# A change to a kernel

A Trainium2 kernel in raw Bass. Each change is traced through the code before it is run; then its result is given, and at the end why.

## The inputs

From the reference program:

~~~python
kernel_name = 'mk_gnn_ffn_d1_gnn_r32_c3d6ba'
~~~

The reference program's inputs, by name, type and shape:

~~~text
x: float32 [3125, 256]
src: int32 [53125]
dst: int32 [53125]
edge_attr_64: float32 [53125, 64]
node_vec1: float32 [3125, 1]
L0_gnn_W_self: float32 [256, 256]
L0_gnn_W_func: float32 [256, 256]
L0_gnn_W_att: float32 [1, 576]
L0_ffn_router_w: float32 [8, 256]
L0_ffn_w1: float32 [8, 682, 256]
L0_ffn_w2: float32 [8, 256, 682]
L0_ffn_w3: float32 [8, 682, 256]
~~~

## The kernel

This version passes the check below. Parts that the changes do not touch are left out, as marked.

~~~python
from contextlib import ExitStack
import concourse.bass as bass
from concourse import mybir
P = 128
N, C, EDGES, EF = 3125, 256, 53125, 64
E, H = 8, 682
TILES = -(-N // P)
NP = TILES * P
G = 512
KG = G // P
LOADS = 8
GROUPS = -(-EDGES // (LOADS * G)) * LOADS
RING = 4
PAIRS = GROUPS * TILES
PAD_DST = TILES * P
AHEAD = 12
BATCH = 4
BC = BATCH * KG
WIN = 40
# ... lines 20 to 26 stand in the diff
PARTS = ((0, 16), (16, 40), (40, 72), (72, GROUPS))
PART_AT = (0, 0, 9, 20)
COPY_AT = (0, 7, 18, 29)
PART_LOADS = [(a // W_GROUPS, b // W_GROUPS) for a, b in PARTS]
VECTORS_AT = {**{n + 2: n for n in range(10, 23)}, 30: 23, 31: 24, 32: 25}
X_LOADS = ((0, 1), (1, 2), (3, 4), (7, 6), (13, 6), (19, 6))
BLOCKS = [(a, min(G, NP - a)) for a in range(0, NP, G)]
ZR = C + 2
TR = C + E
X_SLOTS = TILES * C // (KG * ZR)
KC = C // P
HC = [(a, min(P, H - a)) for a in range(0, H, P)]
NH = len(HC)
HA = 3 * P
HB = H - HA
REST = HC[-1][1]
HALF_P = P // 2
HPAD = NH * P
W1_AT, W3_AT, W2_AT = 0, KC * H, 2 * KC * H
WE = W2_AT + NH * C
RAW = 3
PIECES = ((0, 2 * WE // 3), (2 * WE // 3, WE))
CHUNKS = [(i * WE // 8, (i + 1) * WE // 8) for i in range(8)]
SLOTS = (2 * N + E * (P - 1)) // P
DUMP = NP
OUT_ROWS = NP + P
NODE_RING = AHEAD // BATCH
SUM_LAG = 4
# ... lines 55 to 65 stand in the diff
CHUNK = 3
CHUNKS_OF = [-(-2 * (hi - lo) // CHUNK) for lo, hi in ROUTES]
CELLS = E * TILES
HALF_CELLS = CELLS // 2
HALF_ID = 1600
LATE = max(H + 2 * HPAD + 2 * C + C, KC * NP)
EPS = 1e-5
MASKED = -1e30
NO_MAX = -1e26
assert GROUPS <= P and PAIRS % LOADS == 0 and AHEAD % BATCH == 0 and GROUPS % BATCH == 0
assert HALF_CELLS <= P and NP <= 2 * HALF_ID and HALF_ID <= 2048
assert SLOTS % RING == 0 and GROUPS % 2 == 0 and SETTLED % BATCH == 0
def build(nc, x, src, src_batch, dst, dst_by_edge, dst_ends, mark_rows, wt, w_func, w_func_t, w_self_t, att_nodes, att_edge,
          router, experts, out):
    fp32, i32, fp16, fp32r = mybir.dt.float32, mybir.dt.int32, mybir.dt.float16, mybir.dt.float32r
    ALU, ACT, AX = mybir.AluOpType, mybir.ActivationFunctionType, mybir.AxisListType
    ztab = nc.dram_tensor("ztab", [NP, ZR], fp32, kind="Internal").ap()
    marks_tab = nc.dram_tensor("marks_tab", [2, QE + 2, P], fp32, kind="Internal").ap()
    ttab = nc.dram_tensor("ttab", [NP, TR], fp32, kind="Internal").ap()
    with ExitStack() as ctx:
        def sb(name, shape, dt=fp32):
            return ctx.enter_context(nc.sbuf_tensor(name, shape, dt))
        def sem(name):
            return ctx.enter_context(nc.semaphore(name))
        with nc.sbuf_tensor("early", [P, 5, WE], fp32) as early:
            pass
        split_w = sb("split_w", [P, 4 * WE], fp32r)
        operands = sb("operands", [P, WE], fp32r)
        W = sb("W", [P, RAW, WE])
        acc = sb("acc", [P, (TILES + 1) * ZR])
        late = sb("late", [P, LATE])
# ... lines 97 to 141 left out
        zg, o = carve(ef, 0, [AHEAD * KG, ZR])
# ... lines 143 to 146 left out
        src_here, o = carve(ef, o, [AHEAD // BATCH, BC], i32)
# ... lines 148 to 150 left out
        e_ring, o = carve(ef, o, [AHEAD * KG + 2])
# ... lines 152 to 154 left out
        prob, o = carve(ef, o, [AHEAD * KG])
        prob_neg, o = carve(ef, o, [AHEAD * KG])
# ... lines 157 to 187 left out
        assert o <= AHEAD * KG * ZR
        st6, o = carve(ef, AHEAD * KG * ZR, [NODE_RING, 6])
# ... lines 190 to 201 left out
        assert o <= AHEAD * KG * ZR + TILES * ZR
# ... lines 203 to 327 left out
        batch_src_in = [sem(f"batch_src_in{k}") for k in range(AHEAD // BATCH)]
        stream_over = sem("stream_over")
# ... lines 330 to 385 left out
        with ExitStack() as way:
            def way_sem(name):
                return way.enter_context(nc.semaphore(name))
            z_gathered = [way_sem(f"z_gathered{k}") for k in range(AHEAD)]
# ... lines 390 to 400 left out
            top_ready = way_sem("top_ready")
# ... lines 402 to 408 left out
            sums_added = way_sem("sums_added")
            next_added = way_sem("next_added")
            run_marks_in = [way_sem(f"run_marks_in{k}") for k in range(AHEAD // BATCH)]
        with ExitStack() as way:
# ... lines 413 to 422 left out
            plus_s2 = way_sem("plus_s2")
# ... lines 424 to 435 left out
        def run(eng, total, ring, peel, stages):
            def turn(r, k):
                for lag, stage in stages:
                    q, kk = divmod(k - lag, ring)
                    t = r * ring + (k - lag)
                    if isinstance(t, int) and not 0 <= t < total:
                        continue
                    stage(t, kk, r + q)
            rounds, rest = divmod(total, ring)
            for r in range(peel):
                for k in range(ring):
                    turn(r, k)
            if peel < rounds:
                with eng.Fori(peel, rounds) as r:
                    for k in range(ring):
                        turn(r, k)
            for k in range(rest + max(lag for lag, _ in stages)):
                turn(rounds + k // ring, k % ring)
        def at_least(t, n):
            return not isinstance(t, int) or t >= n
# ... lines 456 to 472 left out
        def split(e, part, piece):
            a, b = PIECES[piece]
            return split_w[:, bass.ds((e % 2) * (2 * WE) + (part * WE + a), b - a)]
# ... lines 476 to 478 left out
        def split_lo(eng, v, e, piece):
            eng.wait_ge(hi_split, 2 * e + (1 + piece))
            if not isinstance(e, int):
# ... lines 482 to 489 left out
        def chunk(b, i):
            lo, hi = ROUTES[b]
            n = hi - lo
            return [(q, lo + q % n, (chunk_no(b, i) % ROUTE_RING) * CHUNK + q % CHUNK)
                    for q in range(i * CHUNK, min((i + 1) * CHUNK, 2 * n))]
        def early_route(t):
            for b, (lo, hi) in enumerate(ROUTES[:-1]):
                i = t - BATCH * (hi - 1)
# ... lines 498 to 504 left out
        def once(eng, value):
            return value if isinstance(value, int) else eng.snap(value)
# ... lines 507 to 513 left out
        def batch(k, r):
            return r * (AHEAD // BATCH) + k // BATCH
        def pair_no(k, r):
            return r * (AHEAD // 2) + k // 2
        def tiled(stage):
            def at_group(t, k, r):
                if t == LAST_AT:
                    stage(TILES - 1, (TILES - 1) % NODE_RING, (TILES - 1) // NODE_RING)
                j = r * NODE_RING + k // BATCH
                if k % BATCH or j >= TILES - 1:
                    return
                stage(j, k // BATCH, r)
            return at_group
# ... lines 527 to 535 left out
        def _(sp):
# ... lines 537 to 554 left out
            for k in range(AHEAD // BATCH):
# ... lines 556 to 585 left out
            def gates_store():
                early = ROUTES[-1][0]
                gates_out = ttab[:, C:TR].rearrange("(t p) e -> p t e", p=P)
                sp.wait_ge(gates_ready, len(ROUTES) - 1)
                sp.dma_start(gates_out[:, 0:early, :], gates[:, 0:early, :]).then_inc(gates_stored, 16)
                sp.wait_ge(gates_ready, len(ROUTES))
# ... lines 592 to 594 left out
            def node_load(j, k, r):
                if at_least(j, NODE_RING):
                    sp.wait_ge(xhn_ready, j - NODE_RING + 1)
                    sp.wait_ge(idle_ready, j - NODE_RING + 1)
                    sp.wait_ge(hs_psum, j - NODE_RING + 1)
                sp.dma_start(x_in[:, k, :], x[cols(j, P), :]).then_inc(x_loaded[k], 16)
                sp.dma_start(hn_in[:, k, :], ztab[cols(j, P), 0:C]).then_inc(x_loaded[k], 16)
                sp.dma_start(hnT_in[:, k, :].rearrange("p (c n) -> p c n", n=P), hnT[:, :, cols(j, P)]).then_inc(x_loaded[k], 16)
            def in_order():
                def src_load(t, k, r):
                    if k % BATCH:
                        return
                    if at_least(t, AHEAD):
                        for i in range(BATCH):
                            sp.wait_ge(z_gathered[k + i], 16 * KG * r)
                        src_of(k // BATCH, batch(k, r))
                    if isinstance(t, int) and t == AHEAD - BATCH:
                        later_vectors(2 * W_RING)
                    if isinstance(t, int) and t in EXPERTS_AFTER:
                        if t == EXPERTS_AFTER[0]:
                            sp.wait_ge(vec_used, W_LOADS)
                        expert_load(EXPERTS_AFTER.index(t))
                def vectors_later(t, k, r):
                    if isinstance(t, int) and t in VECTORS_AT:
                        vectors_load(VECTORS_AT[t])
                def marks_load(t, k, r):
                    if k % BATCH:
                        return
                    b = batch(k, r)
                    slot = k // BATCH
                    if at_least(t, AHEAD):
                        sp.wait_ge(runs_ready, b - AHEAD // BATCH + 1)
                    for i, (of, lo) in enumerate(((0, 0), (0, 1), (1, 2), (1, 1))):
# ... lines 628 to 636 stand in the diff
            def general():
                later_vectors(W_LOADS)
                sp.wait_ge(edge_score_ready, len(PARTS))
                def load(n, k, r):
                    g = group(n)
                    if at_least(n, LOADS):
                        sp.wait_ge(load_gathered[k], 16 * KG * r)
                    sp.dma_start(src_in[:, k, :], src[bass.ds(g, 1), :, :].rearrange("g p k -> p (g k)"))\
                        .then_inc(src_dst_loaded[k], 16)
                    if at_least(n, LOADS):
                        sp.wait_ge(masked, n - LOADS + 1)
                    sp.dma_start(dst_in[:, k * G:(k + 1) * G], dst[bass.ds(g, 1), :].to_broadcast([P, G]))\
                        .then_inc(src_dst_loaded[k], 16)
                def loaded(n, k, r):
                    sp.wait_ge(src_dst_loaded[k], 32 * (r + 1))
                    sp.sem_inc(dst_here_now, 1)
                run(sp, PAIRS, LOADS, 2, [(0, load), (2, loaded)])
                sp.wait_ge(stream_over, 1)
                run(sp, TILES, NODE_RING, TILES // NODE_RING, [(0, node_load)])
                for e in range(RAW):
                    expert_load(e)
                gates_store()
            branch(sp, in_order, general)
            sp.wait_ge(logit_ready, TILES)
            for k in range(NODE_RING):
                sp.wait_ge(both_stored[k], 32 * uses(k))
            sp.sem_inc(finish_over, 1)
            for e in range(RAW):
                sp.wait_ge(experts_in[e], 16)
                sp.sem_inc(raw_in, 1)
# ... lines 667 to 676 left out
        def _(pool):
# ... lines 678 to 695 left out
            def in_order():
                pool.wait_ge(z_stored, 16 * len(BLOCKS))
                def gather(t, k, r):
                    pool.wait_ge(batch_src_in[k // BATCH], 16 * (r + 1))
                    if isinstance(t, int) and t == X_SLOTS:
                        pool.wait_ge(early_free, 1)
                        pool.wait_ge(marks_stored, 16 * 6)
                    if at_least(t, AHEAD):
                        pool.wait_ge(sums_psum, t - AHEAD + 1)
# ... lines 705 to 711 left out
                run(pool, GROUPS, AHEAD, GROUPS // AHEAD, [(0, gather)])
            def general():
# ... lines 714 to 729 left out
                run(pool, PAIRS, LOADS, 2, [(0, gather), (1, add_s1)])
# ... lines 731 to 755 left out
            def second_expert(t, k, r):
                if isinstance(t, int) and t == RING - 1:
# ... lines 758 to 760 left out
            run(pool, SLOTS, RING, SLOTS // RING, [(0, gather_rows), (4, add), (0, second_expert), (2, lo_piece)])
        @block.scalar
        def _(act):
# ... lines 764 to 794 left out
            def scores_copy(part):
                n = PARTS[part][1] - PARTS[part][0]
                act.wait_ge(vec_used, PART_LOADS[part][1])
                if part:
                    act.wait_ge(w_back, part)
# ... lines 800 to 804 left out
            def share_of(j, k, r):
# ... lines 806 to 810 left out
            def aggT_copy(j, k, r):
# ... lines 812 to 815 left out
            def idle_of(j, k, r):
# ... lines 817 to 822 left out
            def std2(j, k, r):
# ... lines 824 to 826 left out
            def hn_second(j, k, r):
# ... lines 828 to 833 left out
            def hn2T_copy(j, k, r):
# ... lines 835 to 838 left out
            def x2_store(j, k, r):
                act.wait_ge(x2_ready, j + 1)
                act.dma_start(out[cols(j, P), :], x2[:, k, :]).then_inc(both_stored[k], 16)
            def hn2_store(j, k, r):
                act.wait_ge(hn2_ready, j + 1)
                act.dma_start(ttab[cols(j, P), 0:C], hn[:, k, :]).then_inc(both_stored[k], 16)
            def exp_of(b):
                n = ROUTES[b][1] - ROUTES[b][0]
# ... lines 847 to 857 left out
            def in_order():
                def later_scores(t, k, r):
                    for part in range(1, len(PARTS)):
                        if isinstance(t, int) and t == COPY_AT[part]:
                            scores_copy(part)
                def route(t, k, r):
                    b, i = early_route(t)
                    if i == 1:
                        exp_of(b)
                def back_copy(t, k, r):
                    if k % BATCH:
                        return
                    act.wait_ge(runs_back, batch(k, r) + 1)
                    if at_least(t, BATCH):
                        act.wait_ge(top_ready, batch(k, r))
                    nc.scalar.activation(back_sb, ps[4][:, 0:2 * BC], ACT.Copy).then_inc(back_ready, 1)
                def exps(t, k, r):
                    if k % BATCH:
                        return
                    act.wait_ge(below_ready, batch(k, r) + 1)
                    nc.scalar.activation(prob[:, k * KG:k * KG + BC], below, ACT.Exp).then_inc(prob_ready, 1)
                    act.wait_ge(prob_ready, batch(k, r) + 1)
                    nc.scalar.activation(prob_neg[:, k * KG:k * KG + BC], prob[:, k * KG:k * KG + BC], ACT.Copy,
                                         scale=-1.0).then_inc(neg_ready, 1)
                def distance(t, k, r):
                    for c in range(BY_ACT):
                        last = nc.scalar.activation(dist[:, k % 2, c * P:(c + 1) * P], iota_row[:, :], ACT.Abs,
                                                    bias=dst_at[:, cols(t * KG + c, 1)], scale=-1.0)
                    last.then_inc(dist_ready, 1)
                def spread(t, k, r):
                    act.wait_ge(neg_ready, batch(k, r) + 1)
                    act.wait_ge(dist_ready, t + 1)
                    if at_least(t, 3):
                        act.wait_ge(sums_psum, t - 2)
                    for c in range(BY_ACT):
                        at = k * KG + c
# ... lines 894 to 905 stand in the diff
                split_hi(act, 0)
                second_hi()
                keep_tokens()
            def general():
                for part in range(1, len(PARTS)):
                    scores_copy(part)
                def q_copy(s, k, r):
                    if at_least(s, RING):
                        act.wait_ge(scores_psum, s - RING + 1)
                    act.wait_ge(q_of_load, s + 1)
                    nc.scalar.activation(q_step[:, k, :], q[:, cols(s % LOADS, KG)], ACT.Copy).then_inc(q_ready, 1)
                def exps(s, k, r):
                    b = k % 2
                    act.wait_ge(bias_ready, s + 1)
                    if at_least(s, 2):
                        act.wait_ge(probn_ready, s - 1)
                    nc.scalar.activation(e_hi[:, b, :], score[:, b, :], ACT.Exp, bias=bias[:, b, 0:1],
                                         scale=1.0).then_inc(exps_done, 1)
                    nc.scalar.activation(e_lo[:, b, :], score[:, b, :], ACT.Exp, bias=bias[:, b, 1:2],
                                         scale=SLOPE).then_inc(exps_done, 1)
                    if at_least(s, RING):
                        act.wait_ge(acc_done, s - RING + 1)
                    nc.scalar.activation(corr[:, k:k + 1], bias[:, b, 2:3], ACT.Exp).then_inc(exps_done, 1)
                def probT_copy(s, k, r):
                    act.wait_ge(probT_psum, s + 1)
                    if at_least(s, 2):
                        act.wait_ge(sum_psum, s - 1)
                    nc.scalar.activation(probT[:, k % 2, :], ps[2 + k % 2][:, 0:G], ACT.Copy)\
                        .then_inc(probT_ready, 1)
                run(act, PAIRS, RING, 2, [(0, q_copy), (2, exps), (3, probT_copy)])
                run(act, TILES, NODE_RING, TILES // NODE_RING, [(0, share_of), (1, aggT_copy), (0, idle_of), (3, std2), (3, x2_store),
                                                   (4, hn_second), (4, hn2_store), (5, hn2T_copy)])
                for b in range(len(ROUTES)):
# ... lines 939 to 945 left out
            def hi_parts(t, k, r):
                if isinstance(t, int) and t < 2:
                    return
                if isinstance(t, int) and t == 2:
# ... lines 950 to 977 left out
            run(act, SLOTS, RING, 1, [(0, hi_parts), (1, silu_first), (2, hidT_copy), (0, xT_copy), (1, silu_second)])
        @block.tensor
        def _(pe):
# ... lines 981 to 1030 left out
            def scores_of(n):
                part = [b > n for a, b in PART_LOADS].index(True)
                first, end = PARTS[part]
                if n == PART_LOADS[part][0] and part:
                    pe.wait_ge(edge_score_ready, part)
# ... lines 1036 to 1041 left out
            def scores_back(part):
                n = PARTS[part][1] - PARTS[part][0]
                pe.wait_ge(w_copied, part + 1)
# ... lines 1045 to 1059 left out
            def node_parts(j, k, r):
# ... lines 1061 to 1070 left out
            def hn2_T(j, k, r):
# ... lines 1072 to 1075 left out
            def logits_of(j, k, r):
# ... lines 1077 to 1084 left out
            def route_rest(first):
                for b in range(first, len(ROUTES)):
# ... lines 1087 to 1094 left out
            def rank_of(b):
                lo, hi = ROUTES[b]
                n = hi - lo
                ranks = ps[5][:, RANK_AT:RANK_AT + n * E].rearrange("p (e t) -> p e t", t=n)
                if b:
                    pe.wait_ge(choice_ready, 3 * b)
                pe.wait_ge(choice_ready, 3 * b + 1)
                mm(ranks, ones[:, 0:P], seen.unsqueeze(2).to_broadcast([P, E, n]), start=True, stop=False)
                mm(ranks, not_after[:, :], both[:, :, 0:n], start=False, stop=False)
                pe.wait_ge(choice_ready, 3 * b + 2)
                last = mm(ranks, ones[:, 0:P], prefix[:, :, 0:n], start=False, stop=True)
                if b == len(ROUTES) - 1:
                    totals = ps[5][:, RANK_AT + RB * E:RANK_AT + (RB + 1) * E]
                    mm(totals, ones[:, 0:P], seen, start=True, stop=False)
                    last = mm(totals, ones[:, 0:P], prefix[:, :, n - 1], start=False, stop=True)
                last.then_inc(rank_psum, 1)
            def tokens_of(b, i):
                pe.wait_ge(onehot_ready, chunk_no(b, i) + 1)
                for q, j, at in chunk(b, i):
                    last = mm(ps[1][0:HALF_CELLS, 0:2 * P], hot_cell[:, at, :], hot_row[:, at, :], start=(b == 0 and q == 0),
                              stop=(b == len(ROUTES) - 1 and q == 2 * (ROUTES[b][1] - ROUTES[b][0]) - 1))
                last.then_inc(token_psum, 1)
            def slots_of():
                pe.wait_ge(pick_ready, 2)
                for h in range(2):
                    last = mm(ps[2][:, 0:SLOTS], kept[0:HALF_CELLS, h, :], pick[0:HALF_CELLS, h, :], start=(h == 0),
                              stop=(h == 1))
                last.then_inc(token_psum, 1)
            def in_order():
                def route(t, k, r):
                    b, i = early_route(t)
# ... lines 1126 to 1132 stand in the diff
                def later_scores(t, k, r):
                    for part in range(1, len(PARTS)):
                        if isinstance(t, int) and 0 <= t - PART_AT[part] < PART_LOADS[part][1] - PART_LOADS[part][0]:
                            scores_of(PART_LOADS[part][0] + t - PART_AT[part])
                        if isinstance(t, int) and t == COPY_AT[part] + 1:
                            scores_back(part)
                def score_rows_of(t, k, r):
                    if k % BATCH:
                        return
                    at = k * KG
                    pe.wait_ge(e_ready, t + BATCH + 1 if not isinstance(t, int) else min(t + BATCH + 1, GROUPS))
                    if at_least(t, BATCH):
                        pe.wait_ge(runs_ready, batch(k, r))
                    for i, (lo, order) in enumerate(((0, ident), (1, ident), (2, mirror), (1, mirror))):
                        last = mm(ps[0][0:BC, i * P:(i + 1) * P], e_ring[:, at + lo:at + lo + BC], order[:, :],
                                  start=True, stop=True)
                    last.then_inc(rows_psum, 1)
                def runs_T(t, k, r):
                    if k % BATCH:
                        return
                    pe.wait_ge(runs_ready, batch(k, r) + 1)
                    if at_least(t, BATCH):
                        pe.wait_ge(back_ready, batch(k, r))
                    if at_least(t, BEHIND * BATCH):
                        pe.wait_ge(aggT_ready, batch(k, r) - BEHIND + 1)
                    for i in range(2):
                        last = mm(ps[4][:, i * BC:(i + 1) * BC], run_max[0:BC, (2 * i + 1) * P:(2 * i + 2) * P],
                                  ident[0:BC, 0:BC], start=True, stop=True)
                    last.then_inc(runs_back, 1)
                def mirror_back(t, k, r):
                    if k % BATCH:
# ... lines 1164 to 1170 stand in the diff
                    rows_back = j + BEHIND
                    pe.wait_ge(back_ready, min(rows_back, GROUPS // BATCH) if isinstance(j, int) else rows_back)
                    share_T(j, k, r)
                def weighted(t, k, r):
                    u = pair_no(k, r)
                    pe.wait_ge(hot_prob, t + 1)
                    pe.wait_ge(hot_prob_too, t + 1)
                    if k % 2 == 0 and at_least(u, 2):
                        pe.wait_ge(sums_added, u - 1)
                        pe.wait_ge(next_added, u - 1)
                    for c in range(KG):
# ... lines 1182 to 1191 stand in the diff
                    for n in range(*PART_LOADS[part]):
                        scores_of(n)
                    scores_back(part)
                pe.wait_ge(edge_score_ready, len(PARTS))
                def scores(s, k, r):
                    pe.wait_ge(q_ready, s + 1)
                    if at_least(s, 2):
                        pe.wait_ge(max_done, s - 1)
                    for c in range(KG):
                        last = mm(ps[k % 2][:, c * P:(c + 1) * P], q_step[:, k, c:c + 1].to_broadcast([P, P]),
                                  ident[:, :], start=True, stop=True)
                    last.then_inc(scores_psum, 1)
                def prob_T(s, k, r):
                    b = k % 2
                    pe.wait_ge(probn_ready, s + 1)
                    if at_least(s, 2):
                        pe.wait_ge(probT_ready, s - 1)
                    transposed(ps[2 + b], prob_n[:, b, :], KG).then_inc(probT_psum, 1)
                def weighted(s, k, r):
                    b = k % 2
                    at = once(pe, (s % LOADS) * (KG * ZR))
                    pe.wait_ge(probT_ready, s + 1)
                    if at_least(s, 2):
                        pe.wait_ge(acc_done, s - 1)
                    for c in range(KG):
                        last = mm(ps[4 + b][:, 0:ZR], probT[:, b, c * P:(c + 1) * P], zg_flat[:, bass.ds(at + c * ZR, ZR)],
                                  start=(c == 0), stop=(c == KG - 1))
                    last.then_inc(sum_psum, 1)
                run(pe, PAIRS, RING, 2, [(0, scores), (3, weighted), (2, prob_T)])
                run(pe, TILES, NODE_RING, TILES // NODE_RING, [(0, share_T), (1, node_parts), (5, hn2_T), (5, logits_of)])
# ... lines 1222 to 1226 left out
            def tokens_T(t, k, r):
# ... lines 1228 to 1231 left out
                if isinstance(t, int) and t == 0:
                    stay_busy(8)
            def up(e, k, lo, n, banks):
                at = once(pe, (e % 2) * (2 * WE) + lo)
                for bank, w in zip(banks, (W1_AT, W3_AT)):
                    passes = [(x, part * WE, c) for x, part in ((xT_hi, 0), (xT_hi, 1), (xT_lo, 0))
                              for c in range(KC)]
                    for i, (x, part, c) in enumerate(passes):
                        last = mm(bank[:, 0:n], x[:, (k % 2 * KC + c) * P:(k % 2 * KC + c + 1) * P],
                                  split_w[:, bass.ds(at + (part + w + c * H), n)], start=(i == 0),
# ... lines 1242 to 1284 left out
            run(pe, SLOTS, RING, 1, [(1, up_first), (2, hidden_T), (0, tokens_T), (1, up_second), (2, down)])
        @block.vector
        def _(dve):
# ... lines 1288 to 1337 left out
            v.tensor_tensor(order_bad[:, 0:(GROUPS - SETTLED) // BATCH],
                            first_f.rearrange("p (j b) -> p j b", b=BATCH)[:, SETTLED // BATCH:GROUPS // BATCH, 0],
                            thr[:, 0:(GROUPS - SETTLED) // BATCH], ALU.is_lt)
            v.memset(order_bad[:, (GROUPS - SETTLED) // BATCH:TILES], 0.0)
# ... lines 1342 to 1385 left out
            def scores_kept(part):
                a, b = PARTS[part]
                dve.wait_ge(w_back, part + 1)
                v.tensor_copy(edge_score[:, a * KG:b * KG].rearrange("p (g c) -> p c g", c=KG),
                              ps[1][:, 0:(b - a) * KG].rearrange("p (c g) -> p c g", c=KG)).then_inc(edge_score_ready, 1)
                dve.wait_ge(edge_score_ready, part + 1)
# ... lines 1392 to 1399 left out
            def x_plus_hn(j, k, r):
                dve.wait_ge(x_loaded[k], 48 * (r + 1))
                v.tensor_tensor(x_hn[:, k, :], x_in[:, k, :], hn_in[:, k, :], ALU.add).then_inc(xhn_ready, 1)
            def where_edge(j, k, r):
# ... lines 1404 to 1407 left out
            def residual(j, k, r):
# ... lines 1409 to 1415 left out
            def stats2(j, k, r):
                dve.wait_ge(x2_ready, j + 1)
                v.bn_stats(st6[:, k, :], x2[:, k, :]).then_inc(bn2_done, 1)
            def mean_var2(j, k, r):
# ... lines 1420 to 1422 left out
            def inv_std2(j, k, r):
                dve.wait_ge(std2_ready, j + 1)
                v.reciprocal(norm2[:, k, 1:2], norm2[:, k, 0:1]).then_inc(rstd2_ready, 1)
            def neg_mean2(j, k, r):
# ... lines 1427 to 1429 left out
            def logit_copy(j, k, r):
                dve.wait_ge(logit_psum, j + 1)
                v.tensor_copy(logits[:, cols(j, E)], router_bank(j)[:, C:C + E]).then_inc(logit_ready, 1)
            def tiles_of(b):
                lo, hi = ROUTES[b]
                n = hi - lo
# ... lines 1436 to 1439 left out
                lg = logits[:, lo * E:hi * E].rearrange("p (t e) -> p t e", e=E)
                return lo, hi, n, lg, over_e, view
            def largest_of(b, of, best, top):
                lo, hi, n, lg, over_e, view = tiles_of(b)
# ... lines 1444 to 1449 left out
            def first_choice(b):
                lo, hi, n, lg, over_e, view = tiles_of(b)
                best = per_tile[:, 0, 0:n]
                dve.wait_ge(logit_ready, hi)
# ... lines 1454 to 1456 left out
            def second_choice(b):
                lo, hi, n, lg, over_e, view = tiles_of(b)
# ... lines 1459 to 1466 left out
                if hi == TILES:
                    link(chosen)
                    chosen = v.tensor_tensor(both[:, :, n - 1], both[:, :, n - 1], valid[:, hi - 1:hi].to_broadcast([P, E]),
# ... lines 1470 to 1476 left out
            def gates_of(b):
                lo, hi, n, lg, over_e, view = tiles_of(b)
# ... lines 1479 to 1487 left out
                v.tensor_tensor(gates[:, lo:hi, :], view(rest), over_e(inv), ALU.mult).then_inc(gates_ready, 1)
            def ranks_of(b):
                lo, hi, n, lg, over_e, view = tiles_of(b)
                m = 2 * n
                dve.wait_ge(rank_psum, b + 1)
                if hi == TILES:
# ... lines 1494 to 1500 left out
                if hi < TILES:
# ... lines 1502 to 1509 left out
                if hi == TILES:
# ... lines 1511 to 1520 left out
            def route_rest(first):
                for b in range(first, len(ROUTES)):
# ... lines 1523 to 1540 left out
                last.then_inc(pick_ready, 1)
                dve.wait_ge(token_psum, sum(CHUNKS_OF) + 1)
                v.tensor_scalar(unused, ps[2][:, 0:SLOTS], 0.0, dump_p, ALU.is_equal, ALU.mult)
                link(v.tensor_scalar(upper, ps[2][:, 0:SLOTS], 0.0, None, ALU.is_gt))
                link(v.scalar_tensor_tensor(tok, ps[2][:, 0:SLOTS], float(HALF_ID), upper, ALU.add, ALU.subtract))
                pair = slot_rows[:, :].rearrange("p (t c) -> p t c", c=2)
                v.tensor_copy(pair[:, :, 0], tok)
                v.tensor_tensor(pair[:, :, 1], tok, unused, ALU.add).then_inc(slots_ready, 1)
                link(v.tensor_tensor(exp_cmp, e8[:, 2, 1:E].unsqueeze(1).to_broadcast([P, SLOTS, E - 1]),
                                     iota_row[:, 0:SLOTS].unsqueeze(2).to_broadcast([P, SLOTS, E - 1]), ALU.is_le))
                link(v.tensor_reduce(exp_f, exp_cmp, AX.X, ALU.add))
                v.tensor_copy(expert_of[0:1, :], exp_f[0:1, :]).then_inc(expert_ready, 1)
                v.memset(hid[:, :, H:HPAD], 0.0)
            links_before = count[0]
            def in_order():
                count[0] = links_before
                def route(t, k, r):
                    b, i = early_route(t)
                    if i == 0:
                        first_choice(b)
                    elif i == 1:
                        second_choice(b)
                    elif i == 2:
                        prefix_of(b)
                    elif i == 3:
                        gates_of(b)
                    elif i == 7:
                        ranks_of(b)
                    elif b is not None and 8 <= i < 8 + CHUNKS_OF[b]:
                        one_hots(b, i - 8)
                near = iota_row[:, 0:WIN].unsqueeze(1).to_broadcast([P, KG, WIN])
                at_window = []
                def later_scores(t, k, r):
                    for part in range(1, len(PARTS)):
                        if isinstance(t, int) and t == COPY_AT[part] + 3:
                            scores_kept(part)
                def runs(t, k, r):
                    if k % BATCH:
                        return
                    b = batch(k, r)
                    dve.wait_ge(rows_psum, b + 1)
                    dve.wait_ge(run_marks_in[k // BATCH], 16 * 4 * (r + 1))
                    if at_least(t, BATCH):
                        dve.wait_ge(runs_back, b)
                    held(dve)
                    v.tensor_tensor_scan(run_max[0:BC, :], run_marks[k // BATCH][0:BC, :], ps[0][0:BC, 0:G], MASKED,
                                         ALU.add, ALU.max).then_inc(runs_ready, 1)
                def plus_s1(t, k, r):
                    at_window.append(window(dve, t))
                    dve.wait_ge(z_gathered[k], 16 * KG * (r + 1))
                    v.tensor_tensor(score0[:, k % 2, :], edge_score[:, cols(t, KG)],
                                    zg[:, k * KG:(k + 1) * KG, C], ALU.add).then_inc(with_s1, 1)
                    v.tensor_tensor(hot, near, dst_rel[:, cols(t, KG)].unsqueeze(2).to_broadcast([P, KG, WIN]),
                                    ALU.is_equal).then_inc(hot_ready, 1)
                def s2_at(t, k, r):
                    dve.wait_ge(hot_ready, t + 1)
                    v.tensor_tensor(hot_s2, hot, s2_row[:, bass.ds(at_window.pop(), WIN)].unsqueeze(1)
                                    .to_broadcast([P, KG, WIN]), ALU.mult).then_inc(hot_s2_ready, 1)
                def s2_sum(t, k, r):
                    dve.wait_ge(hot_s2_ready, t + 1)
                    v.tensor_reduce(from_dst[:, k % 2, :], hot_s2, AX.X, ALU.add).then_inc(from_dst_ready, 1)
                def plus_s2(t, k, r):
                    dve.wait_ge(with_s1, t + 1)
                    dve.wait_ge(from_dst_ready, t + 1)
                    v.tensor_tensor(score1[:, k % 2, :], score0[:, k % 2, :], from_dst[:, k % 2, :], ALU.add)\
                        .then_inc(with_both, 1)
                def leaky(t, k, r):
                    dve.wait_ge(with_both, t + 1)
                    places = [(1 + k * KG, 0, KG)]
                    if k == 0:
                        places.insert(0, (1 + AHEAD * KG, 0, 1))
                    if k == AHEAD - 1:
# ... lines 1613 to 1617 left out
                def largest(t, k, r):
                    if k % BATCH:
                        return
                    b = batch(k, r)
                    dve.wait_ge(back_ready, b + 1)
                    dve.wait_ge(mirrored, b + 1)
                    v.tensor_tensor(seg_max, back_sb[:, 0:BC], ps[5][:, 0:BC], ALU.max).then_inc(top_ready, 1)
                def spread_rest(t, k, r):
                    dve.wait_ge(prob_ready, batch(k, r) + 1)
                    if at_least(t, 3):
                        dve.wait_ge(sums_psum, t - 2)
                    for c in range(BY_ACT, KG):
                        at = k * KG + c
                        last = v.tensor_scalar(prob_hot[:, k % 3, c * P:(c + 1) * P], iota_row[:, :],
                                               dst_at[:, cols(t * KG + c, 1)], prob[:, at:at + 1], ALU.is_equal, ALU.mult)
                    last.then_inc(hot_prob_too, 1)
                def shifted_down(t, k, r):
                    if k % BATCH:
                        return
                    dve.wait_ge(top_ready, batch(k, r) + 1)
                    v.tensor_tensor(below, e_ring[:, 1 + k * KG:1 + k * KG + BC], seg_max, ALU.subtract)\
                        .then_inc(below_ready, 1)
                def add_sums(t, k, r):
                    if k % 2 == 0:
                        return
                    u = pair_no(k, r)
                    at = tile_at(dve, t - 1)
                    dve.wait_ge(sums_psum, t + 1)
                    if isinstance(t, int) and t == 1:
                        dve.wait_ge(ones_set, 2)
                    if at_least(u, 1):
                        dve.wait_ge(sums_added, u)
                        dve.wait_ge(next_added, u)
                    for to, of, done in ((at, here_first, sums_added), (at + ZR, here_next, next_added)):
                        v.scalar_tensor_tensor(acc[:, bass.ds(to, ZR)], ps[2 + k // 2 % 2][:, 0:ZR], of[:, cols(t - 1, 1)],
                                               acc[:, bass.ds(to, ZR)], ALU.mult, ALU.add).then_inc(done, 1)
                def settled_den(j, k, r):
                    pairs = j * (BATCH // 2) + SETTLED // 2
                    if isinstance(j, int):
                        pairs = min(pairs, GROUPS // 2)
# ... lines 1658 to 1671 stand in the diff
                for part in range(1, len(PARTS)):
                    scores_kept(part)
                dve.wait_ge(ones_set, 2)
                v.memset(scal_by_tile[:, :, 2], NO_MAX).then_inc(scal_set, 1)
                v.tensor_scalar(scal_by_tile[:, :, 1], scal_by_tile[:, :, 0], SLOPE, None, ALU.mult).then_inc(scal_set, 1)
                dve.wait_ge(scal_set, 2)
                def mask_of(s, k, r):
                    dve.wait_ge(dst_here_now, s + 1)
                    v.tensor_scalar(mask[:, k % 2, :], dst_in[:, cols(s % LOADS, G)], node(s),
                                    MASKED, ALU.not_equal, ALU.mult).then_inc(masked, 1)
                def largest(s, k, r):
                    b = k % 2
                    dve.wait_ge(masked, s + 1)
                    dve.wait_ge(scores_psum, s + 1)
                    held(dve)
                    v.tensor_tensor_reduce(out=score[:, b, :], in0=ps[b][:, 0:G], in1=mask[:, b, :], scale=1.0,
                                           scalar=2 * MASKED, op0=ALU.add, op1=ALU.max,
                                           accum_out=small[:, k, 0:1]).then_inc(max_done, 1)
                def with_s2(s, k, r):
                    dve.wait_ge(max_done, s + 1)
                    v.tensor_scalar(small[:, k, 1:2], small[:, k, 0:1], terms(s)[:, 0:1], None, ALU.add)\
                        .then_inc(plus_s2, 1)
                def leaky(s, k, r):
                    dve.wait_ge(plus_s2, s + 1)
                    v.scalar_tensor_tensor(small[:, k, 2:3], small[:, k, 1:2], SLOPE, small[:, k, 1:2], ALU.mult,
                                           ALU.max).then_inc(leaky_done, 1)
                def new_max(s, k, r):
                    dve.wait_ge(leaky_done, s + 1)
                    if at_least(s, 1):
                        dve.wait_ge(run_done, s)
# ... lines 1702 to 1722 left out
                run(dve, PAIRS, RING, 2, [(1, largest), (2, keep_max), (0, mask_of), (1, with_s2),
                                          (SUM_LAG, add_sum), (1, leaky), (2, probs_of), (1, new_max)])
                dve.wait_ge(acc_done, PAIRS)
                v.memset(tick[:, :], 0.0).then_inc(stream_over, 1)
                run(dve, TILES, NODE_RING, TILES // NODE_RING, [(0, den_of), (0, x_plus_hn), (2, where_edge), (2, residual), (2, stats2),
                                                   (2, mean_var2), (3, inv_std2), (3, neg_mean2), (6, logit_copy)])
# ... lines 1729 to 1753 left out
            def hid_second(t, k, r):
# ... lines 1755 to 1759 left out
                if isinstance(t, int) and t == 0:
                    high_turns()
            def xT_low(t, k, r):
# ... lines 1763 to 1766 left out
                if isinstance(t, int) and t == 0:
                    low_turns()
            def hidT_low(t, k, r):
                if at_least(t, 1):
                    dve.wait_ge(y_psum, t)
                for bank, lo, hi, copied in ((ps[6], 0, 4, 1), (ps[7], 4, 5, 2)):
                    dve.wait_ge(hidT_hi_ready, 2 * t + copied)
                    at = slice(lo * P, hi * P)
                    v.tensor_tensor(hidT_lo[:, at], bank[:, lo % 4 * P:lo % 4 * P + (hi - lo) * P],
# ... lines 1776 to 1779 left out
            def lo_piece(t, k, r):
                if isinstance(t, int) and t < 2:
# ... lines 1782 to 1794 left out
            run(dve, SLOTS, RING, 1, [(1, hid_first), (2, hidT_low), (0, xT_low), (1, hid_second), (2, gated),
# ... lines 1796 to 1847 left out
~~~

## The check

Each version is built for the chip and then run in the instruction-level simulator with its race detector on. The run must end, and the outputs must be finite and agree with the reference within bounds. A version can fail by a data race, a semaphore race, a deadlock, NaN or inf, wrong values, a read of memory that it has not written, or a refusal by the build. The simulator fills memory that was never written with NaN and refuses most reads of bytes that still belong to an earlier tile. The race detector takes semaphore waits and drains, with what follows from them, as order. Queue order serves between TensorE's matmuls and transposes, except in the row-tile case below; on another engine it does not order a compute instruction's write after an earlier compute instruction's read, whatever the distance. It also counts as data races, when nothing orders them, two engines on one PSUM bank and 32-partition quadrant, reads included; two matmuls from different row tiles of one tiling mode into one bank and quadrant; and two Pool instructions in which different Q7 cores both read or both write the same 16 partitions, the cores being counted from each operand's start partition. A wait on an engine's compute instruction covers its earlier compute instructions. Most reads of SBUF or PSUM bytes last written under another tensor's name are refused, padding included.

## Change 1, to the kernel above

~~~diff
--- before.py
+++ after.py
@@ -20,7 +20,7 @@
 PAIR = 2 * G
 SETTLED = 12
 BY_ACT = 2
-BEHIND = SETTLED // BATCH + 2
+BEHIND = SETTLED // BATCH + 1
 W_RING = 5
 W_GROUPS = 4
 W_LOADS = GROUPS // W_GROUPS
@@ -55,11 +55,11 @@
 SLOPE = 0.01
 QE = GROUPS * G // P
 EXPERTS_AFTER = (44,)
-BUSY_FROM, BUSY_TO = GROUPS - SETTLED - 7, GROUPS - SETTLED + 2
+BUSY_FROM, BUSY_TO = GROUPS - SETTLED - 6, GROUPS - SETTLED + 2
 LAST_AT = BATCH * (TILES - 2) + 1
 PEEL = GROUPS // AHEAD
 SP_PEEL = GROUPS // AHEAD
-ROUTES = ((0, 8), (8, 16), (16, TILES))
+ROUTES = ((0, 8), (8, 17), (17, TILES))
 RB = max(hi - lo for lo, hi in ROUTES)
 ROUTE_RING = 2
 RANK_AT = 2 * BC
@@ -628,9 +628,8 @@
                         sp.dma_start(run_marks[slot][0:BC, i * P:(i + 1) * P],
                                      marks_tab[of, bass.ds(b * BC + lo, BC), :]).then_inc(run_marks_in[slot], 16)
                 run(sp, GROUPS, AHEAD, SP_PEEL, [(0, src_load), (0, vectors_later), (0, marks_load),
-                                                 (SETTLED + 13, tiled(node_load))])
-                sp.wait_ge(sums_added, GROUPS // 2)
-                sp.wait_ge(next_added, GROUPS // 2)
+                                                 (SETTLED + 6, tiled(node_load))])
+                sp.wait_ge(stream_over, 1)
                 expert_load(1)
                 gates_store()
                 expert_load(2)
@@ -894,12 +893,11 @@
                         last = nc.scalar.activation(prob_hot[:, k % 3, c * P:(c + 1) * P], dist[:, k % 2, c * P:(c + 1) * P],
                                                     ACT.Relu, bias=prob[:, at:at + 1], scale=prob_neg[:, at:at + 1])
                     last.then_inc(hot_prob, 1)
-                run(act, GROUPS, AHEAD, PEEL, [(7, exps), (7, spread), (6, back_copy), (6, distance), (0, later_scores),
-                                               (SETTLED + 12, tiled(aggT_copy)), (SETTLED + 10, tiled(share_of)),
-                                               (SETTLED + 10, tiled(idle_of)), (SETTLED + 16, tiled(std2)),
-                                               (SETTLED + 15, tiled(x2_store)), (SETTLED + 18, tiled(hn_second)),
-                                               (SETTLED + 20, tiled(hn2T_copy)), (SETTLED + 19, tiled(hn2_store)),
-                                               (SETTLED + 22, route)])
+                run(act, GROUPS, AHEAD, PEEL, [(5, back_copy), (SETTLED + 11, tiled(std2)), (SETTLED + 7, tiled(share_of)),
+                                               (SETTLED + 7, tiled(idle_of)), (6, spread), (SETTLED + 8, tiled(aggT_copy)),
+                                               (SETTLED + 12, tiled(hn2T_copy)), (5, distance), (5, exps),
+                                               (SETTLED + 11, tiled(x2_store)), (SETTLED + 11, tiled(hn_second)),
+                                               (SETTLED + 12, tiled(hn2_store)), (0, later_scores), (SETTLED + 13, route)])
                 exp_of(len(ROUTES) - 1)
                 act.wait_ge(experts_in[0], 16)
                 act.wait_ge(sums_psum, GROUPS)
@@ -1126,7 +1124,7 @@
                     if BUSY_FROM <= t < BUSY_TO:
                         stay_busy(2)
                     if i == 6:
-                        pe.wait_ge(top_ready, min(ROUTES[b][1] + 8, GROUPS // BATCH))
+                        pe.wait_ge(top_ready, min(ROUTES[b][1] + 6, GROUPS // BATCH))
                         rank_of(b)
                     elif b is not None and i >= 9:
                         tokens_of(b, i - 9)
@@ -1164,7 +1162,7 @@
                         return
                     pe.wait_ge(back_ready, batch(k, r) + 1)
                     for b, (lo, hi) in enumerate(ROUTES[:-1]):
-                        if batch(k, r) == hi + 8:
+                        if batch(k, r) == hi + 6:
                             pe.wait_ge(choice_ready, 3 * b + 3)
                     mm(ps[5][:, 0:BC], mirror[:, :], back_sb[:, BC:2 * BC], start=True, stop=True).then_inc(mirrored, 1)
                 def share_behind(j, k, r):
@@ -1182,10 +1180,10 @@
                         last = mm(ps[2 + k // 2 % 2][:, 0:ZR], prob_hot[:, k % 3, c * P:(c + 1) * P], zg[:, k * KG + c, :],
                                   start=(k % 2 == 0 and c == 0), stop=(k % 2 == 1 and c == KG - 1))
                     last.then_inc(sums_psum, 1)
-                run(pe, GROUPS, AHEAD, PEEL, [(4, score_rows_of), (8, weighted), (6, mirror_back),
-                                              (SETTLED + 11, tiled(share_behind)), (SETTLED + 13, tiled(node_parts)),
-                                              (SETTLED + 19, tiled(hn2_T)), (SETTLED + 21, tiled(logits_of)),
-                                              (5, runs_T), (SETTLED + 22, route), (0, later_scores)])
+                run(pe, GROUPS, AHEAD, PEEL, [(5, mirror_back), (SETTLED + 12, tiled(hn2_T)),
+                                              (6, weighted), (SETTLED + 7, tiled(share_behind)),
+                                              (SETTLED + 9, tiled(node_parts)), (SETTLED + 12, tiled(logits_of)),
+                                              (4, score_rows_of), (4, runs_T), (SETTLED + 13, route), (0, later_scores)])
                 route_rest(len(ROUTES) - 1)
             def general():
                 for part in range(1, len(PARTS)):
@@ -1658,14 +1656,14 @@
                     dve.wait_ge(sums_added, pairs)
                     dve.wait_ge(next_added, pairs)
                     den_of(j, k, r)
-                run(dve, GROUPS, AHEAD, PEEL, [(5, runs), (7, largest), (0, plus_s1), (7, shifted_down), (9, add_sums),
-                                               (0, s2_at), (SETTLED + 9, tiled(settled_den)),
-                                               (SETTLED + 14, tiled(where_edge)), (0, s2_sum),
-                                               (SETTLED + 13, tiled(x_plus_hn)), (SETTLED + 14, tiled(residual)),
-                                               (0, plus_s2), (SETTLED + 15, tiled(stats2)), (SETTLED + 17, tiled(inv_std2)),
-                                               (0, leaky), (SETTLED + 15, tiled(mean_var2)),
-                                               (SETTLED + 17, tiled(neg_mean2)), (SETTLED + 22, tiled(logit_copy)),
-                                               (7, spread_rest), (0, later_scores), (SETTLED + 22, route)])
+                run(dve, GROUPS, AHEAD, PEEL, [(6, spread_rest), (SETTLED + 13, tiled(logit_copy)), (0, plus_s1),
+                                               (5, largest), (7, add_sums), (0, s2_at), (5, shifted_down),
+                                               (SETTLED + 6, tiled(settled_den)), (SETTLED + 10, tiled(where_edge)),
+                                               (SETTLED + 11, tiled(inv_std2)), (0, s2_sum), (SETTLED + 8, tiled(x_plus_hn)),
+                                               (SETTLED + 10, tiled(residual)), (SETTLED + 11, tiled(neg_mean2)),
+                                               (0, plus_s2), (SETTLED + 10, tiled(stats2)), (0, leaky),
+                                               (SETTLED + 10, tiled(mean_var2)), (4, runs), (0, later_scores),
+                                               (SETTLED + 13, route)])
                 v.memset(tick[:, :], 0.0).then_inc(stream_over, 1)
                 route_rest(len(ROUTES) - 1)
             def general():
~~~

### Trace

1. Hunks in order.
- Constants: `BEHIND` 5 to 4 (PSUM bank 4 sharing); `BUSY_FROM` 85 to 86; `ROUTES` split at 17 instead of 16.
- SP: `node_load` lag 25 to 18; the waits on `sums_added` and `next_added` give way to `stream_over`.
- ACT: new lags and order (`spread` 6, `back_copy`, `distance`, `exps` 5, tile stages 19 to 24, `route` 25).
- PE: the `top_ready` wait becomes hi+6, the `choice_ready` wait moves to batch hi+6 (bank 5), with new lags and order.
- DVE: new lags and order (`runs` 4, `largest` and `shifted_down` 5, `spread_rest` 6, `add_sums` 7, `settled_den` 18).

2. Sizes. TILES = 25, GROUPS = 104, 26 batches, BC = 16. `PEEL` = 8, so 96 turns and the tail are unrolled with integer `t`. Tile j < 24 acts at t = 4j, tile 24 at t = 93. `ROUTES` lengths are 8, 9, 8, so RB stays 9 and `CHUNKS_OF` is 6, 6, 6. Ranks fill columns 32 to 103 of bank 5 for b = 1, and the totals stay at 104 to 111. `gates_store` takes `ROUTES[-1][0]` = 17, the end of route 1, after two `gates_ready`. The sizes agree.

3. Does bank 4 still have one owner at a time? PE issues `runs_T(b)` at turn 4b+4 and `share_behind(j)` at 4j+19. `rows_back = j + BEHIND` waits for `back_ready` j+4, the copy of batch j+3 (ACT turn 4j+17). The next `runs_T`, batch j+4 at PE turn 4j+20, waits `aggT_ready` (j+4)-4+1 = j+1, tile j's copy at ACT turn 4j+20.
- First trip: batch 4 at turn 20 waits for tile 0, whose share is at turn 19.
- Late: batch 25 at turn 104 waits for tile 21, share at 103, copy at 104.
- Tiles 22 to 24 use min(…, 26) = 26, and batch 25 was issued at 104.

ACT reaches `aggT_copy` after `spread`, which needs only earlier turns. The handover is exact in both directions.

4. Is bank 5 safe between the mirror and the ranks? `rank_of(b)` is at i = 6: PE turn 4(hi-1)+6+25 = 4hi+27. It waits `top_ready` hi+6, batch hi+5's `largest`, DVE turn 4hi+25. PE's `mirror_back(hi+5)` is at 4hi+25 and `mirror_back(hi+6)` at 4hi+29, so the rank falls between. The latter waits `choice_ready` 3b+3. `ranks_of` on DVE is at turn 4hi+28, before `largest(hi+6)` at 4hi+29. For b = 0 these are batch 14 and turns 59 to 61; for b = 1 batch 23, turns 95 to 97, within 26 batches. The increments of `choice_ready` are on left-out lines, but the value 3b+3 is unchanged. No wait here looks forward.

5. Is there a cycle in the score chain at one turn? Turn 4b+4: DVE `leaky(4b+4)` raises `e_ready`, PE `score_rows_of(b)` needs t+5 of it, DVE `runs(b)` comes after `leaky` in the list, and PE `runs_T(b)` follows `score_rows_of`. Turn 4b+5: ACT `back_copy` is first, PE `mirror_back` first, then DVE `largest`, `shifted_down`, then ACT `exps`, which stands behind `spread(4b-1)` whose probabilities are a batch older. Turn 4b+6: `spread` and `spread_rest` find `neg_ready` and `prob_ready` b+1 from the turn before; `weighted` follows. `add_sums(t)` at t+7 follows `weighted(t)` at t+6. `weighted` of pair u needs `sums_added` u-1, DVE turn 2u+4, at PE turn 2u+6. The chain descends.

6. `settled_den(j)` at DVE turn 4j+18 waits for 2j+6 pairs. The last is t = 4j+11, added at turn 4j+18. Could DVE wait on itself? `add_sums` stands before `settled_den` in the list, so the increment is issued first. Tile 23 at turn 110 wants 52; t = 103 is added at turn 110, also earlier in the list. Tile 24 is at 111.

7. Same-engine overwrites, where queue order does not count. ACT `distance(t)` writes `dist[:, k % 2]`, read by `spread(t-2)`. `spread(t-1)`, just ahead of it in that turn, waits `dist_ready` t, that is `distance(t-1)`, issued after `spread(t-2)`; that wait covers the read. DVE `largest(b+1)` overwrites `seg_max`, read by `shifted_down(b)` at 4b+5: it waits `back_ready` b+2, which follows `runs_back` and so `runs(b+1)` at 4b+8, a later DVE instruction. `below` is rewritten only after `back_copy(b+1)` at 4b+9, behind `exps(b)` at 4b+5. `prob_hot` keeps its `sums_psum` t-2 waits, and `plus_s1`, `s2_at`, `s2_sum`, `plus_s2`, `leaky` keep their mutual order.

8. Tile pipeline. `node_load(j)` at SP turn 4j+18 waits for tile j-3: xhn at DVE 4j+8, idle at ACT 4j+7, node products at PE 4j+9, all earlier. Then share 19, aggT copy 20, `x_plus_hn` 20, `node_parts` 21, `where_edge`, `residual`, `stats2`, `mean_var2` 22 in that list order, `std2` 23, `inv_std2` then `neg_mean2` 23, `hn_second` 23, `hn2_T` 24, `hn2T_copy` 24, `logits_of` 24, `logit_copy` 25. The closest loop is turn 4j+24: PE `hn2_T`, then `weighted`, which needs ACT `spread`; ACT passes `spread` and `aggT_copy(j+1)` (share at 4j+23) before `hn2T_copy`; PE `logits_of` follows. At turn 4j+23 `std2` is ahead of `hn_second`, so `inv_std2` is not stuck. Bank assignments in `node_parts`, `hn2_T` and `logits_of` are left out; node to logit fell from 9 turns to 4 with tiles still 4 apart. `first_choice` needs tile hi-1's copy in its own turn, and `logit_copy` is earlier in that list.

9. Does `stream_over` replace enough? The memset that raises it follows DVE's whole loop, hence every `sums_added` and `next_added`; the wait is stronger. Could it hang? DVE's loop needs nothing that SP issues after it: `expert_load(1)` and `gates_store` come later, and SP's last `node_load` is at turn 111 inside its run. Each branch prints one increment.

10. `stay_busy` now starts at t = 86, turn 111, its bank left out. `share_behind(23)` precedes it at turn 111 and `weighted` ended at 109; an order over DVE's last sum depends on share lines left out.

11. Weighing. The riskiest new access is the share in bank 4 with `BEHIND` = 4, closed by `back_ready` j+4 on one side and `aggT_ready` b-3 on the other. Bank 5 closes by hi+6 on both sides. No fault is found on the printed lines; the residual risk is an unseen bank reuse in the tile stages. The forecast is a pass.

Verdict before the run: it passes the check (chance of passing: 81 in 100).

### Result

The version deadlocked.

~~~text
DeadlockException: Deadlock detected!
simulate(): machine quiescent with 8 timeline(s) still parked — deadlock:
  Core 0: DVE waits for PE, PE waits for DVE.
  The program has branches, so an instruction said to be still to come may never run.
  Core 0: DVE is stuck at I-16724 (TensorTensor, kernel.py:1622): mirrored (Sem240) is 4 and must be >= 5. PE I-10744 (Matmult, kernel.py:1167) would add 1, but comes 3 instructions after I-10740, where PE is stuck; 21 more instructions would add to it.
  Core 0: PE is stuck at I-10740 (EventSemaphore, just before kernel.py:1037): edge_score_ready (Sem112) is 2 and must be >= 3. DVE I-16743 (TensorCopy, kernel.py:1387) would add 1, but comes 8 instructions after I-16724, where DVE is stuck; 1 more instruction would add to it.
  Core 0: ACT is stuck at I-7319 (Activation, kernel.py:877): below_ready (Sem242) is 4 and must be >= 5. DVE I-16734 (TensorTensor, kernel.py:1636) would add 1, but comes 3 instructions after I-16724, where DVE is stuck; 21 more instructions would add to it.
  Core 0: SP is stuck at I-636 (DMACopy, kernel.py:560): vec_used (Sem108) is 18 and must be >= 19. PE I-10742 (Matmult, kernel.py:1037) would add 1, but comes 2 instructions after I-10740, where PE is stuck; 7 more instructions would add to it.
  Core 0: PL is stuck at I-2014 (EventSemaphore, just before kernel.py:706): sums_psum (Sem248) is 15 and must be >= 16. PE I-10750 (Matmult, kernel.py:1180) would add 1, but comes 8 instructions after I-10740, where
~~~

## Trying a fix

DVE waits in `largest` for `mirrored` 5: batch 4, now at turn 16+5 = 21. PE adds that in `mirror_back(4)`, first at turn 21, but is parked in `scores_of`, where part 3 starts at `PART_AT[3]` = 20 and needs `edge_score_ready` 3. DVE supplies it in `scores_kept(2)` at `COPY_AT[2] + 3` = 21, late in its list, behind `largest`. At the old lags 6 and 7 batch 4 met turns 22 and 23, so the change of `mirror_back` and `largest` to 5 closed the cycle. ACT, SP and the truncated PL line only follow. The repair must put `scores_kept(2)` ahead of `largest(4)`. Copying at `COPY_AT[part] + 2` does so at turn 20 without changing the new list orders, and aligns all three parts with PE's start turns.

~~~diff
--- before.py
+++ after.py
@@ -1571,5 +1571,5 @@
                 def later_scores(t, k, r):
                     for part in range(1, len(PARTS)):
-                        if isinstance(t, int) and t == COPY_AT[part] + 3:
+                        if isinstance(t, int) and t == COPY_AT[part] + 2:
                             scores_kept(part)
                 def runs(t, k, r):
~~~

`scores_kept` now runs at DVE turns 9, 20 and 31, each one turn after PE's `scores_back`, which follows ACT's copy by one. At turn 20 DVE's `runs(4)` needs `score_rows_of(4)`, listed before `later_scores` on PE, so neither engine waits ahead. The semaphore counts and the waits that order `ps[1]` stay. A later fault in left-out tile or rank lines could have been hidden by this early stop; that is the main risk. Chance of passing: 77 in 100.

The patched version passed the check.

The pass confirms that the cycle is gone; the patched version was not run on a chip. The patch cures it and keeps the change's lags, giving up one turn of slack before DVE's `w_back` wait. Two claims were too strong. "must put `scores_kept(2)` ahead of `largest(4)`": by the printed lines `PART_AT[3]` = 21 would instead let `mirror_back(4)` run first (not run). "all three parts": no PE part starts at turn 31.

## Why change 1 failed

Each engine's list runs in order, so a wait late in one turn holds back every stage of the next. PE may therefore wait at turn 20 only for a DVE increment that needs nothing that PE issues after that wait. The old lag of `largest`, two turns longer, had kept that true. A chip would hang too (not run): the Trainium skill's page on debugging hangs names unsatisfiable semaphore waits as a cause.

The trace in hindsight. Step 5 went wrong. It paired "PE `mirror_back` first, then DVE `largest`" at turn 4b+5 and concluded "The chain descends", without asking what PE must finish to reach turn 4b+5. No step traced `later_scores`, although it stands in all three reordered lists and keeps lag 0 while the stages it meets moved around it.

Putting `PART_AT = (0, 0, 9, 20)` beside `COPY_AT[part] + 3` shows PE waiting at turns 9 and 20 for DVE turns 10 and 21. At turn 10 DVE's demand is harmless: `largest` acts only on batch starts, and `add_sums` of t = 3 needs `weighted` at PE turn 9, ahead of `later_scores`. Turn 21 is b = 4 in step 5's own formula.

Step 8's "closest loop is turn 4j+24" does not reach `later_scores` and could not show this cycle. Its "tiles still 4 apart" leaves out tile 24, which by step 2 follows tile 23 by one turn; the failure does not turn on that. Step 11 was wrong: it said "No fault is found on the printed lines" and put the residual risk in an unseen bank reuse, while both halves of the cycle stand on printed lines. The bank 4, bank 5 and route counts in steps 2 to 4 recount correctly, but do not reach this wait.

To carry over. When the lags of a software pipeline are shortened, list also the stages whose lag did not change, those that fire at fixed turns among them; for each wait on another engine, check that nothing which that engine must pass before the increment needs an instruction that the waiting engine issues after the wait.
